# A change to a kernel

A Trainium2 kernel in raw Bass. Each change is traced through the code before it is run; then its result is given, and at the end why.

## The inputs

From the reference program:

~~~python
kernel_name = 'mk_vit_tower_cls_d1_tok_img768_r4_ca2e52'
~~~

The reference program's inputs, by name, type and shape:

~~~text
x: float32 [16, 3, 128, 128]
cls_tok: float32 [1, 1, 192]
L0_tok_pl_w: float32 [192, 3, 16, 16]
L0_tok_pl_b: float32 [192]
L0_tok_pl_dw: float32 [192, 1, 3, 3]
L0_tok_pl_pw: float32 [192, 192, 1, 1]
L0_tok_pl_pwb: float32 [192]
L0_tok_pg_w1: float32 [192, 768, 1, 1]
L0_tok_pg_b1: float32 [192]
L0_tok_pg_dw: float32 [192, 1, 3, 3]
L0_tok_pg_pw: float32 [192, 192, 1, 1]
L0_tok_pg_pwb: float32 [192]
L0_tok_pg_w2: float32 [192, 192, 1, 1]
L0_tok_pg_b2: float32 [192]
L0_tok_alpha: float32 [1, 192, 1, 1]
L0_tok_f1_dw: float32 [192, 1, 3, 3]
L0_tok_f1_pw: float32 [192, 192, 1, 1]
L0_tok_f1_pwb: float32 [192]
L0_tok_f2_dw: float32 [192, 1, 3, 3]
L0_tok_f2_pw: float32 [192, 192, 1, 1]
L0_tok_f2_pwb: float32 [192]
L0_tok_f3_dw: float32 [192, 1, 3, 3]
L0_tok_f3_pw: float32 [192, 192, 1, 1]
L0_tok_f3_pwb: float32 [192]
L0_tok_ln_g: float32 [192]
L0_tok_ln_b: float32 [192]
L0_tok_cls: float32 [1, 1, 192]
L0_attn_gamma: float32 [192]
L0_attn_beta: float32 [192]
L0_attn_w_qkv: float32 [2304, 192]
L0_attn_w_out: float32 [192, 768]
L0_attn_b_out: float32 [192]
L0_attn_sparsity: float32 []
L0_ffn_router_w: float32 [8, 192]
L0_ffn_Wg: float32 [8, 768, 192]
L0_ffn_Wu: float32 [8, 768, 192]
L0_ffn_Wd: float32 [8, 192, 768]
~~~

## The kernel

This version passes the check below. Parts that the changes do not touch are left out, as marked.

~~~python
from contextlib import ExitStack
import concourse.bass as bass
from concourse import mybir
F32 = mybir.dt.float32
F32R = mybir.dt.float32r
BF16 = mybir.dt.bfloat16
I32 = mybir.dt.int32
U32 = mybir.dt.uint32
ALU = mybir.AluOpType
ACT = mybir.ActivationFunctionType
AX = mybir.AxisListType
B, C, IMG, PATCH = 16, 3, 128, 16
G = IMG // PATCH
S = G * G
D = 192
HD = D // 2
NP_ = B * S
NT = NP_ + 2 * B
BH = B // 2
HALF = NP_ // 2
KC = C * PATCH * PATCH // 128
HEADS, DH = 12, 64
INNER = HEADS * DH
KEYS = S + 2
TT = 9
E, HID = 8, 4 * D
HC = HID // 128
EPS = 1e-5
ROWS = [128] * 8 + [NT - NP_]
FREE0, FREE1 = 16512, 229344
PL_B, PL_PWB, PG_B1, PG_PWB, PG_B2, ALPHA, F1_PWB, F2_PWB = range(8)
F3_PWB, LN_G, LN_B, GAMMA, BETA, B_OUT, CLS0, CLS1 = range(8)
DW_PL, DW_PG, DW_F1, DW_F2, DW_F3 = range(5)
PW_PL, PW_PG, PW_G2, PW_F1, PW_F2, PW_F3 = range(6)
BLOCKS = [(0, 3, 384), (3, 3, 384), (6, 3, NT - 768)]
def build_tower(nc, patches, plw, w1t, haar, ident_d, vecs_d, dws_d, pws_d, rows_d, sparsity, wqkv_d, wout_d,
                router_d, iota_d, wgu_d, wd_d, out):
    ctx = ExitStack()
    with ctx:
        o_scr = nc.dram_tensor("o_scratch", (NT, INNER), F32, kind="Internal").ap()
        plan = {}
        def place(zone, name, shape, dt):
            n = 1
            for k in shape[1:]:
                n *= k
            n *= 2 if dt == BF16 else 4
            at = (plan[zone] + 31) // 32 * 32
            plan[zone] = at + n
            assert plan[zone] <= FREE1, (name, plan[zone])
            return nc.alloc_sbuf_tensor_at(name, list(shape), dt, offset=at)
        def sem(name):
            return ctx.enter_context(nc.semaphore(name))
        def due(v):
            return not (isinstance(v, int) and v <= 0)
        plan["kept"] = FREE0
        ident = place("kept", "ident", [128, 128], F32)
        ones = place("kept", "ones", [128, 128], F32)
        rows = place("kept", "rows", [128, 6, D], F32)
        H = place("kept", "H", [128, TT, D], F32)
        vecs = place("kept", "vecs", [HD, 8, 2], F32)
        dws = place("kept", "dws", [HD, 2, 5, 9], F32)
        router = place("kept", "router", [128, 2, E], F32)
        iota = place("kept", "iota", [128, E], F32)
        gate = place("kept", "gate", [HD, 4, 2], F32)
        bn = place("kept", "bn", [128, TT, 6], F32)
        mv = place("kept", "mv", [128, TT, 2], F32)
        rstd = place("kept", "rstd", [128, 4, TT], F32)
        wsum = place("kept", "wsum", [128, 2, 96], F32)
        wabs = place("kept", "wabs", [128, 2], F32)
        wscale = place("kept", "wscale", [128, 8], F32)
        qrank = place("kept", "qrank", [128, 4], F32)
        thr = place("kept", "thr", [128, TT], I32)
        cand = place("kept", "cand", [128, TT], I32)
        biti = place("kept", "biti", [128, TT], I32)
        bitf = place("kept", "bitf", [128, TT], F32)
        hitb = place("kept", "hitb", [128, TT], I32)
        cnt = place("kept", "cnt", [128, TT], F32)
        junk = place("kept", "junk", [128, 2, INNER], BF16)
        logit = place("kept", "logit", [128, TT, E], F32)
        top8 = place("kept", "top8", [128, TT, 8], F32)
        idx8 = place("kept", "idx8", [128, TT, 8], U32)
        idxf = place("kept", "idxf", [128, TT, 2], F32)
        topw = place("kept", "topw", [128, 4, TT], F32)
        wsel = place("kept", "wsel", [128, 2, TT, E], F32)
        wE = place("kept", "wE", [128, TT, E], F32)
        Tqkv = place("kept", "Tqkv", [HD, 2, 3 * INNER], F32R)
        Tout = place("kept", "Tout", [128, HC, D], F32R)
        W0 = plan["kept"]
# ... lines 89 to 101 left out
        pws = place("tok", "pws", [HD, 6, 2, D], F32)
        wq_raw = place("tok", "wq_raw", [HD, 2, 3 * INNER], F32)
        wo_raw = place("tok", "wo_raw", [128, HC, D], F32)
        neg1 = place("tok", "neg1", [128, 3 * INNER], F32)
        plan["att"] = W0
        Z = place("att", "Z", [128, TT, D], F32)
        AB = place("att", "AB", [128, TT, D], F32)
        XH = place("att", "XH", [HD, 2, NT], F32R)
        XL = place("att", "XL", [HD, 2, NT], F32R)
        QKT = place("att", "QKT", [128, 12, NT], F32)
# ... lines 112 to 120 left out
        O = place("att", "O", [128, TT, INNER], F32)
        plan["out"] = W0
        OA = place("out", "OA", [128, TT, INNER], F32)
        OH = place("out", "OH", [128, HC, NT], F32R)
        OL = place("out", "OL", [128, HC, NT], F32R)
# ... lines 126 to 130 left out
        X6 = place("moe", "X6", [128, TT, 256], F32)
        XFh = place("moe", "XFh", [128, 2, NT], F32R)
        XFl = place("moe", "XFl", [128, 2, NT], F32R)
        raw_b = place("moe", "raw_b", [128, 2 * HID], F32)
        raw_d = place("moe", "raw_d", [128, HC, D], F32)
# ... lines 136 to 144 left out
        PS = ctx.enter_context(nc.psum_tensor("PS", [128, 8, 512], F32))
# ... lines 146 to 151 left out
        pads_zero, h8_zero = sem("pads_zero"), sem("h8_zero")
        fold_done, fold_copied = sem("fold_done"), sem("fold_copied")
        tanh_done, gate_done = sem("tanh_done"), sem("gate_done")
        job_done, job_copied = sem("job_done"), sem("job_copied")
        tap_done, mix_done = sem("tap_done"), sem("mix_done")
        wsum_ready, wmean_ready, wmean_read = sem("wsum_ready"), sem("wmean_ready"), sem("wmean_read")
        dve_done = sem("dve_done")
        var_ready, std_ready = sem("var_ready"), sem("std_ready")
        abs_in, abs_done = sem("abs_in"), sem("abs_done")
        sel1_step, sel2_step = sem("sel1_step"), sem("sel2_step")
        masked1, xT_done, xh_done, xl_done = (sem(n) for n in ("masked1", "xT_done", "xh_done", "xl_done"))
        qk_done, qk_copied_a, qk_copied_d = sem("qk_done"), sem("qk_copied_a"), sem("qk_copied_d")
        qkb_ready, xb_ready = sem("qkb_ready"), sem("xb_ready")
        scores_done, v_done, pT_done, pv_done = (sem(n) for n in ("scores_done", "v_done", "pT_done", "pv_done"))
        max_done, shifted, exp_done = sem("max_done"), sem("shifted"), sem("exp_done")
        pT_copied, v_copied, recip_done, o_ready = (sem(n) for n in ("pT_copied", "v_copied", "recip_done", "o_ready"))
        o_stored = [sem("o_stored0"), sem("o_stored1")]
        masked2, oT_done, oh_done, ol_done = (sem(n) for n in ("masked2", "oT_done", "oh_done", "ol_done"))
        proj_done, proj_added = sem("proj_done"), sem("proj_added")
# ... lines 171 to 178 left out
        JOBS = [("loc", 0), ("loc", 1), ("g", 0), ("g", 1), (PW_PL, 0), (PW_PL, 1), (PW_PG, 0), (PW_PG, 1),
                (PW_G2, 0), (PW_G2, 1), (PW_F1, 0), (PW_F1, 1), (PW_F2, 0), (PW_F2, 1), (PW_F3, 0), (PW_F3, 1)]
        DWS = [(DW_PL, 0), (DW_PL, 1), (DW_PG, 0), (DW_PG, 1), (DW_F1, 0), (DW_F1, 1), (DW_F2, 0), (DW_F2, 1),
# ... lines 182 to 185 left out
        def window(pad, m, h, dy, dx):
            return pad[:, m, h, dy:dy + G, dx:dx + G, :].rearrange("p y x b -> p y (x b)")
        def inside(pad, m, h):
            return window(pad, m, h, 1, 1)
        def cols(t, m, h):
            return t[:, m, h * HALF:(h + 1) * HALF].rearrange("p (y n) -> p y n", y=G)
        def slot(h):
            return h % 2 * (HEADS // 2) + h // 2
        def patch_rows(b):
            return bass.DynSlice(b + (b // BH) * (HALF - BH), S, step=BH)
        def batch_cols(t, b):
            return t[:, :, patch_rows(b)], t[:, :, NP_:NT].rearrange("p c (k b) -> p c k b", k=2)[:, :, :, bass.ts(b, 1)]
        def moe_columns(n):
            t0, nt, w = BLOCKS[n]
            return slice(t0 * 128, t0 * 128 + w)
        @block.sync
        def _(sp):
# ... lines 203 to 207 left out
            def store_o(b, r):
                sp.wait_ge(o_ready, b + 1)
                sp.dma_start(o_scr[patch_rows(b), :], o_b[r][0:S].rearrange("p h d -> p (h d)")).then_inc(o_stored[r], 16)
                sp.dma_start(o_scr[NP_:NT, :].rearrange("(k b) n -> k b n", k=2)[:, bass.ts(b, 1), :],
                             o_b[r][S:KEYS].rearrange("p h d -> p (h d)").unsqueeze(1)).then_inc(o_stored[r], 16)
            with sp.Fori(0, B // 2) as j:
                store_o(2 * j, 0)
# ... lines 215 to 217 left out
            for t in range(TT):
                sp.dma_start(O[0:ROWS[t], t, :], o_scr[t * 128:t * 128 + ROWS[t], :]).then_inc(l_o[t], 16)
            sp.wait_ge(xfl_done, TT)
            def load_expert(e):
                if due(3 * e):
                    sp.wait_ge(w_lo, 3 * e)
                sp.dma_start(raw_a[:], wgu_d[bass.ts(e, 1), 0:128, :].rearrange("e p n -> (e p) n")).then_inc(l_exp, 16)
                for half in range(2):
                    sp.dma_start(raw_b[64 * half:64 * half + 64, :],
                                 wgu_d[bass.ts(e, 1), 128:D, :].rearrange("e p n -> (e p) n")).then_inc(l_exp, 16)
                sp.dma_start(raw_d[:], wd_d[bass.ts(e, 1)].rearrange("e p c n -> (e p) c n")).then_inc(l_exp, 16)
# ... lines 229 to 240 left out
        def _(pool):
# ... lines 242 to 245 left out
            pool.dma_start(rows[:], rows_d[0:6, :].partition_broadcast(128)).then_inc(l_rows, 16)
            pool.dma_start(qrank[:, 0:1], sparsity.partition_broadcast(128)).then_inc(l_small, 16)
            pool.dma_start(iota[:], iota_d).then_inc(l_small, 16)
            pool.dma_start(router[:, 0, :], router_d[0:128, :]).then_inc(l_small, 16)
            pool.dma_start(router[0:64, 1, :], router_d[128:D, :]).then_inc(l_small, 16)
# ... lines 251 to 253 left out
            def x_copies(b, r):
                if due(b - 1):
                    pool.wait_ge(v_done, b - 1)
                for src, dst in ((XH, xh_b[r]), (XL, xl_b[r])):
                    a, c = batch_cols(src.bitcast(F32), b)
                    pool.tensor_copy(dst[:, :, 0:S], a)
                    last = pool.tensor_copy(dst[:, :, S:KEYS].unsqueeze(3), c)
                last.then_inc(xb_ready, 1)
# ... lines 262 to 268 left out
            def rests(e, r):
                pool.wait_ge(w_hi, 3 * (e + 1))
                if not (isinstance(e, int) and e < 2):
                    if due(TT * (e - 1)):
                        pool.wait_ge(down_done, TT * (e - 1))
                pool.tensor_tensor(Wl[r][:], raw_a[:], Wh[r].bitcast(F32)[:], ALU.subtract).then_inc(w_lo, 1)
                pool.wait_ge(w_lo, 3 * e + 1)
                pool.tensor_tensor(Wm[r][64:128, :], raw_b[64:128, :], Wm[r].bitcast(F32)[64:128, :],
                                   ALU.subtract).then_inc(w_lo, 1)
                pool.wait_ge(w_lo, 3 * e + 2)
                pool.tensor_tensor(Dl_[r][:], raw_d[:], Dh_[r].bitcast(F32)[:], ALU.subtract).then_inc(w_lo, 1)
            rests(0, 0)
            rests(1, 1)
# ... lines 282 to 285 left out
        def _(act):
# ... lines 287 to 299 left out
            for j, (kind, h) in enumerate(JOBS[:14]):
# ... lines 301 to 303 left out
                for m in range(2):
# ... lines 305 to 307 left out
                    bias = {"loc": PL_B, "g": PG_B1, PW_PL: PL_PWB, PW_PG: PG_PWB, PW_F1: F1_PWB, PW_F2: F2_PWB}.get(kind)
                    bias = gate[:, 3, m:m + 1] if bias is None else vecs[:, bias, m:m + 1]
                    if kind == "loc":
                        ins = act.activation(inside(padA, m, h), psv, ACT.Gelu, bias=bias)
# ... lines 312 to 322 left out
                        ins = act.activation(t1[:, m, c], ps, ACT.Relu, bias=bias)
                ins.then_inc(job_copied, 1)
            def sqrt(n):
                if due(n):
                    act.wait_ge(var_ready, n)
                act.activation(rstd[:, 1, :], rstd[:, 0, :], ACT.Sqrt).then_inc(std_ready, 1)
            for n in range(3):
                sqrt(n + 1)
            act.wait_ge(abs_in, 1)
            act.activation(AB[:], Z[:], ACT.Abs).then_inc(abs_done, 1)
            for n in range(6):
                g, c = n // 2, n % 2
                w = 512 if g < 2 else 32
                act.wait_ge(xT_done, n + 1)
                act.activation(XH[:, c, 512 * g:512 * g + w], PS[0:HD, 3 * c + g, 0:w], ACT.Copy).then_inc(xh_done, 1)
            for q in range(0, 36, 2):
                act.wait_ge(qk_done, q + 1)
                act.activation(QKT[:, q // 3, 352 * (q % 3):352 * (q % 3) + 352], PS[:, (6 + q) % 8, 0:352],
                               ACT.Copy).then_inc(qk_copied_a, 1)
            def copy_pT(b):
                act.wait_ge(pT_done, b + 1)
                if due(b):
                    act.wait_ge(pv_done, b)
                act.activation(pT_sb[:].rearrange("p (k h) n -> p k h n", k=2),
                               PS[0:KEYS, 4:6, 0:6 * KEYS].rearrange("p k (h n) -> p k h n", h=6),
                               ACT.Copy).then_inc(pT_copied, 1)
            def copy_v(b, r):
                act.wait_ge(v_done, b + 1)
                if due(b - 1):
                    act.wait_ge(pv_done, b - 1)
                act.activation(v_b[r][:, :, 0:DH].rearrange("p (k h) d -> p k h d", k=2),
                               PS[0:KEYS, 2:4, 0:384].rearrange("p k (h d) -> p k h d", h=6),
                               ACT.Copy).then_inc(v_copied, 1)
            def exp(b, r):
                act.wait_ge(shifted, b + 1)
                if due(b - 1):
                    act.wait_ge(pT_done, b - 1)
                act.activation(p_sb[r][:], s_sb[:], ACT.Exp, scale=wscale[0:KEYS, 4:5]).then_inc(exp_done, 1)
# ... lines 361 to 364 left out
            exp(1, 1)
            with act.Fori(1, B // 2) as j:
                for k in range(2):
                    copy_pT(2 * j + (k - 1))
                    copy_v(2 * j + k, k)
                    exp(2 * j + k, k)
            copy_pT(B - 1)
            for t in range(TT):
                act.wait_ge(l_o[t], 16)
                act.activation(OA[0:ROWS[t], t, :], O[0:ROWS[t], t, :], ACT.Abs).then_inc(abs_done, 1)
            for t in range(TT):
                act.wait_ge(oT_done, t + 1)
                act.activation(OH[:, :, t * 128:t * 128 + ROWS[t]].rearrange("p (k c) n -> p k c n", k=2),
                               PS[:, 2 * (t % 3):2 * (t % 3) + 2, 0:384].rearrange("p k (c n) -> p k c n", c=3)[:, :, :, 0:ROWS[t]],
                               ACT.Copy).then_inc(oh_done, 1)
            sqrt(4)
            for t in range(TT):
                act.wait_ge(xfT_done, t + 1)
                act.activation(XFh[:, :, t * 128:t * 128 + ROWS[t]],
                               PS[:, t % 4, 0:256].rearrange("p (c n) -> p c n", c=2)[:, :, 0:ROWS[t]],
                               ACT.Copy).then_inc(xfh_done, 1)
            act.wait_ge(diff_ready, 1)
            act.activation(topw[:, 1, :], topw[:, 0, :], ACT.Exp).then_inc(exp2_done, 1)
            def highs(e, r):
                act.wait_ge(l_exp, 64 * (e + 1))
                if not (isinstance(e, int) and e < 2):
                    if due(TT * (e - 1)):
                        act.wait_ge(down_done, TT * (e - 1))
                act.activation(Wh[r][:], raw_a[:], ACT.Copy).then_inc(w_hi, 1)
                act.activation(Wm[r][:], raw_b[:], ACT.Copy).then_inc(w_hi, 1)
                act.activation(Dh_[r][:], raw_d[:], ACT.Copy).then_inc(w_hi, 1)
# ... lines 396 to 430 left out
        def _(pe):
# ... lines 432 to 439 left out
            for j, (kind, h) in enumerate(JOBS):
# ... lines 441 to 473 left out
                        for k in range(2):
                            mm = pe.matmul(PS[0:HD, b0 + m, :], pws[:, kind, k, m * HD:m * HD + HD], src[:, k, c],
                                           start=(k == 0), stop=(k == 1))
                mm.then_inc(job_done, 1)
                if j == 0:
                    pe.wait_ge(wsum_ready, 2)
                    pe.wait_ge(fold_copied, 4)
                    pe.matmul(PS[:, 7, 0:1], ones[0:HD, :], wabs[0:HD, 0:1], start=True, stop=True)
                    pe.matmul(PS[:, 7, 1:2], ones[:, :], wabs[:, 1:2], start=True, stop=True).then_inc(wmean_ready, 1)
            pe.wait_ge(l_ident, 16)
            for g in range(3):
                for c in range(2):
                    for t in range(4 * g, min(4 * g + 4, TT)):
                        pe.wait_ge(masked1, t + 1)
                        tr = pe.transpose(PS[0:HD, 3 * c + g, (t % 4) * 128:(t % 4) * 128 + ROWS[t]],
                                          Z[0:ROWS[t], t, c * HD:c * HD + HD], ident[0:ROWS[t], 0:ROWS[t]])
                    tr.then_inc(xT_done, 1)
            pe.wait_ge(xh_done, 6)
            pe.wait_ge(xl_done, 6)
            for q in range(36):
# ... lines 494 to 496 left out
                for c in range(2):
                    for x in (XH, XL):
                        mm = pe.matmul(PS[:, (6 + q) % 8, 0:352], Tqkv[:, c, 128 * m:128 * m + 128],
                                       x[:, c, 352 * n:352 * n + 352], start=(c == 0 and x is XH), stop=(c == 1 and x is XL))
                mm.then_inc(qk_done, 1)
            def scores(b, r):
                pe.wait_ge(qkb_ready, b + 1)
                if due(b):
                    pe.wait_ge(shifted, b)
                for h in range(HEADS):
                    p = 64 * (h % 2)
                    mm = pe.matmul(PS[0:KEYS, h % 2, (h // 2) * KEYS:(h // 2 + 1) * KEYS],
                                   qk_b[r][p:p + 64, h // 2, :], qk_b[r][p:p + 64, 6 + h // 2, :],
                                   start=True, stop=True)
                mm.then_inc(scores_done, 1)
            def values(b, r):
                pe.wait_ge(xb_ready, b + 1)
                if due(b):
                    pe.wait_ge(v_copied, b)
                for k in range(2):
                    for c in range(2):
                        for x in (xh_b, xl_b):
                            mm = pe.matmul(PS[0:KEYS, 2 + k, 0:384], x[r][:, c, :],
                                           Tqkv[:, c, 2 * INNER + 384 * k:2 * INNER + 384 * k + 384],
                                           start=(c == 0 and x is xh_b), stop=(c == 1 and x is xl_b))
                mm.then_inc(v_done, 1)
            def transposed(b, r):
                pe.wait_ge(exp_done, b + 1)
                if due(b):
                    pe.wait_ge(pT_copied, b)
                for h in range(HEADS):
                    tr = pe.transpose(PS[0:KEYS, 4 + h // 6, (h % 6) * KEYS:(h % 6 + 1) * KEYS], p_sb[r][:, h, :],
                                      ident[0:KEYS, 0:KEYS])
                tr.then_inc(pT_done, 1)
            def weighted(b, r):
                pe.wait_ge(pT_copied, b + 1)
                pe.wait_ge(v_copied, b + 1)
                if due(b):
                    pe.wait_ge(o_ready, b)
                for h in range(HEADS):
                    mm = pe.matmul(PS[0:KEYS, 6 + h // 6, (h % 6) * (DH + 1):(h % 6 + 1) * (DH + 1)], pT_sb[:, slot(h), :],
                                   v_b[r][:, h, :], start=True, stop=True)
                mm.then_inc(pv_done, 1)
# ... lines 540 to 546 left out
            weighted(0, 0)
            with pe.Fori(1, B // 2) as j:
                for k in range(2):
                    scores(2 * j + k, k)
# ... lines 551 to 556 left out
            def turn_o(t):
                pe.wait_ge(masked2, t + 1)
                if due(t - 2):
                    pe.wait_ge(ol_done, t - 2)
                for c in range(HC):
                    tr = pe.transpose(PS[:, 2 * (t % 3) + c // 3, (c % 3) * 128:(c % 3) * 128 + ROWS[t]],
                                      O[0:ROWS[t], t, 128 * c:128 * c + 128], ident[0:ROWS[t], 0:ROWS[t]])
                tr.then_inc(oT_done, 1)
            def project(t):
                pe.wait_ge(oh_done, t + 1)
                pe.wait_ge(ol_done, t + 1)
                if due(t - 1):
                    pe.wait_ge(proj_added, t - 1)
                for c in range(HC):
                    for x in (OH, OL):
                        mm = pe.matmul(PS[0:ROWS[t], 6 + t % 2, 0:D], x[:, c, t * 128:t * 128 + ROWS[t]], Tout[:, c, :],
                                       start=(c == 0 and x is OH), stop=(c == HC - 1 and x is OL))
                mm.then_inc(proj_done, 1)
            turn_o(0)
            turn_o(1)
            for t in range(TT):
                if t + 2 < TT:
                    turn_o(t + 2)
                project(t)
            pe.wait_ge(x6_ready, 1)
            for t in range(TT):
                if due(t - 3):
                    pe.wait_ge(xfl_done, t - 3)
                for c in range(2):
                    tr = pe.transpose(PS[:, t % 4, 128 * c:128 * c + ROWS[t]], X6[0:ROWS[t], t, 128 * c:128 * c + 128],
                                      ident[0:ROWS[t], 0:ROWS[t]])
                tr.then_inc(xfT_done, 1)
            pe.wait_ge(xfl_done, TT)
            pe.wait_ge(xfh_done, TT)
            pe.wait_ge(l_small, 64)
            for t in range(TT):
                for c, p in ((0, 128), (1, 64)):
                    for x in (XFh, XFl):
                        mm = pe.matmul(PS[0:ROWS[t], 4, E * t:E * t + E],
                                       x.bitcast(F32)[0:p, c, t * 128:t * 128 + ROWS[t]], router[0:p, c, :],
                                       start=(c == 0 and x is XFh), stop=(c == 1 and x is XFl))
            mm.then_inc(logits_done, 1)
            def gate_up(e2, k):
# ... lines 600 to 618 left out
            def down(e2, k):
# ... lines 620 to 623 left out
                for i in range(3):
                    t = t0 + i
                    d = 3 * k + i
                    if not (isinstance(e2, int) and e2 == 0 and d < 2):
                        if due(18 * e2 + d - 1):
                            pe.wait_ge(down_added, 18 * e2 + d - 1)
                    cs = slice(128 * i, 128 * i + ROWS[t])
                    ps = PS[0:ROWS[t], 6 + d % 2, 0:D]
                    for m in range(HC):
                        pe.matmul(ps, hH[k % 2][:, m, cs], Dh_[r][:, m, :], start=(m == 0), stop=False)
# ... lines 634 to 636 left out
            def pe_pair(e2):
                gate_up(e2, 0)
                for k in range(1, 6):
                    gate_up(e2, k)
                    down(e2, k - 1)
                down(e2, 5)
            pe_pair(0)
            with pe.Fori(1, E // 2) as e2:
                pe_pair(e2)
        @block.vector
        def _(dve):
            count = [0]
            def link(ins):
                count[0] += 1
                ins.then_inc(dve_done, 1)
                dve.wait_ge(dve_done, count[0])
            link(dve.memset(ones[:], 1.0))
            link(dve.memset(wabs[:], 0.0))
            dve.wait_ge(l_wqkv, 16)
            link(dve.tensor_reduce(wsum[0:HD, 0, :], wq_raw[:].rearrange("p c (a n) -> p (c a) n", n=48), AX.X, ALU.add,
                                   apply_absolute_value=True))
            dve.tensor_reduce(wabs[0:HD, 0:1], wsum[0:HD, 0, :], AX.X, ALU.add).then_inc(wsum_ready, 1)
            dve.wait_ge(l_wout, 16)
            link(dve.tensor_reduce(wsum[:, 1, 0:24], wo_raw[:].rearrange("p c (a n) -> p (c a) n", n=48), AX.X, ALU.add,
                                   apply_absolute_value=True))
            dve.tensor_reduce(wabs[:, 1:2], wsum[:, 1, 0:24], AX.X, ALU.add).then_inc(wsum_ready, 1)
            dve.wait_ge(tanh_done, 1)
            dve.tensor_scalar(gate[:, 1, :], gate[:, 0, :], 1.0, 0.5, ALU.add, ALU.mult).then_inc(gate_done, 1)
            dve.wait_ge(gate_done, 1)
            dve.tensor_scalar(gate[:, 2, :], gate[:, 1, :], -1.0, 1.0, ALU.mult, ALU.add).then_inc(gate_done, 1)
            dve.tensor_tensor(gate[:, 3, :], gate[:, 1, :], vecs[:, PG_B2, :], ALU.mult).then_inc(gate_done, 1)
            dve.wait_ge(wmean_ready, 1)
            dve.tensor_scalar(wscale[:, 0:1], PS[:, 7, 0:1], 1.0 / (3 * INNER * D), None, ALU.mult).then_inc(wmean_read, 1)
            dve.tensor_scalar(wscale[:, 1:2], PS[:, 7, 1:2], 1.0 / (INNER * D), None, ALU.mult).then_inc(wmean_read, 1)
            dve.wait_ge(wmean_read, 2)
            link(dve.tensor_scalar(wscale[:, 2:4], wscale[:, 0:2], 1e-8, 0.5, ALU.add, ALU.mult))
            link(dve.scalar_tensor_tensor(wscale[:, 4:5], wscale[:, 0:1], wscale[:, 0:1], wscale[:, 0:1],
                                          ALU.mult, ALU.bypass))
            link(dve.tensor_scalar(wscale[:, 4:5], wscale[:, 4:5], float(DH) ** -0.5, None, ALU.mult))
            link(dve.tensor_tensor(wscale[:, 5:6], wscale[:, 0:1], wscale[:, 1:2], ALU.mult))
            link(dve.tensor_scalar(wscale[:, 6:8], wscale[:, 2:4], -1.0, None, ALU.mult))
            for c in range(2):
                link(dve.tensor_scalar(neg1[0:HD, :], wq_raw[:, c, :], wscale[0:HD, 6:7], None, ALU.is_lt))
                link(dve.scalar_tensor_tensor(Tqkv[:, c, :], wq_raw[:, c, :], wscale[0:HD, 2:3], neg1[0:HD, :],
                                              ALU.is_gt, ALU.subtract))
            flat = wo_raw[:].rearrange("p c n -> p (c n)")
            link(dve.tensor_scalar(neg1[:, 0:HC * D], flat, wscale[:, 7:8], None, ALU.is_lt))
            link(dve.scalar_tensor_tensor(Tout[:].rearrange("p c n -> p (c n)"), flat, wscale[:, 3:4],
                                          neg1[:, 0:HC * D], ALU.is_gt, ALU.subtract))
# ... lines 686 to 704 left out
            for h in range(2):
                dve.wait_ge(job_copied, 9 + h)
                for m in range(2):
                    c = slice(h * HALF, (h + 1) * HALF)
                    dve.scalar_tensor_tensor(inside(padA, m, h), cols(loc, m, h), gate[:, 2, m:m + 1], cols(t1, m, h),
                                             ALU.mult, ALU.add).then_inc(mix_done, 1)
                dve.wait_ge(mix_done, 2 * h + 2)
                dve.wait_ge(job_done, 5 + h)
# ... lines 713 to 717 left out
            for h in range(2):
                dve.wait_ge(job_copied, 13 + h)
                for m in range(2):
                    dve.tensor_tensor(inside(padA, m, h), cols(loc, m, h), cols(t1, m, h), ALU.add).then_inc(mix_done, 1)
                dve.wait_ge(mix_done, 6 + 2 * h)
                dve.wait_ge(job_done, 11 + h)
                depthwise(8 + h)
            dve.wait_ge(l_rows, 16)
            def row(n, k):
                return rows[:, n, :].unsqueeze(1).to_broadcast([128, k, D])
            for h in range(2):
                dve.wait_ge(job_done, 15 + h)
                for k in range(2):
                    t = 4 * h + 2 * k
                    link(dve.tensor_tensor(H[:, t:t + 2, :], PS[:, 2 * (2 + h) + k, 0:2 * D].rearrange("p (t d) -> p t d", t=2),
                                           row(F3_PWB, 2), ALU.add))
            n_ln = [0]
            def norm(src, dst, nt):
                for t in range(nt):
                    ins = dve.bn_stats(bn[:, t, :], src[:, t, 0:D])
                link(ins)
                for t in range(nt):
                    ins = dve.bn_aggr(mv[:, t, :], bn[:, t, :])
                link(ins)
                n_ln[0] += 1
                dve.tensor_scalar(rstd[:, 0, 0:nt], mv[:, 0:nt, 1], EPS, None, ALU.add).then_inc(var_ready, 1)
                dve.wait_ge(std_ready, n_ln[0])
                link(dve.reciprocal(rstd[:, 2, 0:nt], rstd[:, 1, 0:nt]))
                link(dve.tensor_tensor(rstd[:, 3, 0:nt], rstd[:, 2, 0:nt], rstd[:, 2, 0:nt], ALU.mult))
                link(dve.tensor_tensor(rstd[:, 3, 0:nt], rstd[:, 3, 0:nt], rstd[:, 0, 0:nt], ALU.mult))
                link(dve.tensor_scalar(rstd[:, 3, 0:nt], rstd[:, 3, 0:nt], -0.5, 1.5, ALU.mult, ALU.add))
                link(dve.tensor_tensor(rstd[:, 2, 0:nt], rstd[:, 2, 0:nt], rstd[:, 3, 0:nt], ALU.mult))
                for t in range(nt):
                    ins = dve.tensor_scalar(dst[:, t, 0:D], src[:, t, 0:D], mv[:, t, 0:1], rstd[:, 2, t:t + 1],
                                            ALU.subtract, ALU.mult)
                link(ins)
            link(dve.memset(rstd[:], 1.0))
            norm(H, H, 8)
            link(dve.tensor_tensor(H[:, 0:8, :], H[:, 0:8, :], row(LN_G, 8), ALU.mult))
            link(dve.tensor_tensor(H[:, 0:8, :], H[:, 0:8, :], row(LN_B, 8), ALU.add))
            dve.wait_ge(l_cls, 32)
            norm(H, Z, TT)
            norm(Z, Z, TT)
            link(dve.tensor_tensor(Z[:], Z[:], row(GAMMA, TT), ALU.mult))
            dve.tensor_tensor(Z[:], Z[:], row(BETA, TT), ALU.add).then_inc(abs_in, 1)
            dve.wait_ge(l_small, 64)
            for k, n in ((1, D), (2, INNER)):
                link(dve.tensor_scalar(qrank[:, k:k + 1], qrank[:, 0:1], float(n - 1), None, ALU.mult))
                link(dve.tensor_scalar(qrank[:, k:k + 1], qrank[:, k:k + 1], -1.0, float(n - 1), ALU.mult, ALU.add))
            def select(step, mag, n, k):
                link(dve.memset(thr[:], 0))
                link(dve.memset(bitf[:], float(1 << 30)))
                with dve.Fori(0, 31) as i:
                    base = 14 * i
                    dve.tensor_copy(biti[:], bitf[:]).then_inc(step, 1)
                    dve.wait_ge(step, base + 1)
                    dve.tensor_tensor(cand[:], thr[:], biti[:], ALU.bitwise_or).then_inc(step, 1)
                    dve.wait_ge(step, base + 2)
                    for t in range(TT):
                        if t >= 2:
                            dve.wait_ge(step, base + t + 1)
                        dve.tensor_scalar(junk[0:ROWS[t], t % 2, 0:n], mag[0:ROWS[t], t, :],
                                          cand.bitcast(F32)[0:ROWS[t], t:t + 1], None, ALU.is_ge, ALU.add,
                                          accum_out=cnt[0:ROWS[t], t:t + 1]).then_inc(step, 1)
                    dve.wait_ge(step, base + 11)
                    dve.scalar_tensor_tensor(hitb[:], cnt[:], qrank[:, k:k + 1], bitf[:], ALU.is_gt, ALU.mult).then_inc(step, 1)
                    dve.wait_ge(step, base + 12)
                    dve.tensor_tensor(thr[:], thr[:], hitb[:], ALU.bitwise_or).then_inc(step, 1)
                    dve.tensor_scalar(bitf[:], bitf[:], 0.5, None, ALU.mult).then_inc(step, 1)
                    dve.wait_ge(step, base + 14)
            link(dve.memset(cnt[:], 0.0))
            dve.wait_ge(abs_done, 1)
            select(sel1_step, AB, D, 1)
            for t in range(TT):
                dve.scalar_tensor_tensor(Z[:, t, :], AB[:, t, :], thr.bitcast(F32)[:, t:t + 1], Z[:, t, :],
                                         ALU.is_ge, ALU.mult).then_inc(masked1, 1)
            for n in range(6):
                g, c = n // 2, n % 2
                w = 512 if g < 2 else 32
                dve.wait_ge(xh_done, n + 1)
                dve.tensor_tensor(XL[:, c, 512 * g:512 * g + w], PS[0:HD, 3 * c + g, 0:w],
                                  XH.bitcast(F32)[:, c, 512 * g:512 * g + w], ALU.subtract).then_inc(xl_done, 1)
            link(dve.tensor_tensor(H[:], H[:], row(B_OUT, TT), ALU.add))
            for r in range(2):
                link(dve.memset(v_b[r][:, :, DH:DH + 1], 1.0))
# ... lines 803 to 808 left out
            def qk_copies(b, r):
                if due(b - 1):
                    dve.wait_ge(scores_done, b - 1)
                a, c = batch_cols(QKT, b)
                dve.tensor_copy(qk_b[r][:, :, 0:S], a)
                dve.tensor_copy(qk_b[r][:, :, S:KEYS].unsqueeze(3), c).then_inc(qkb_ready, 1)
            def shift(b):
                dve.wait_ge(scores_done, b + 1)
                sc = PS[0:KEYS, 0:2, 0:6 * KEYS].rearrange("p k (h n) -> p k h n", h=6)
                m = mx[:, 0, :].rearrange("p (k h) -> p k h", k=2)
                dve.tensor_reduce(m, sc, AX.X, ALU.max).then_inc(max_done, 1)
                dve.wait_ge(max_done, b + 1)
                if due(b):
                    dve.wait_ge(exp_done, b)
                dve.tensor_tensor(s_sb[:].rearrange("p (k h) n -> p k h n", k=2), sc,
                                  m.unsqueeze(3).to_broadcast([KEYS, 2, 6, KEYS]), ALU.subtract).then_inc(shifted, 1)
            def normalize(b, r):
                dve.wait_ge(pv_done, b + 1)
                pv = PS[0:KEYS, 6:8, 0:6 * (DH + 1)].rearrange("p k (h d) -> p k h d", h=6)
                rc = mx[:, 1, :].rearrange("p (k h) -> p k h", k=2)
                dve.reciprocal(rc.unsqueeze(3), pv[:, :, :, DH:DH + 1]).then_inc(recip_done, 1)
                dve.wait_ge(recip_done, b + 1)
                if not (isinstance(b, int) and b < 2):
                    if due(16 * b - 16 * r):
                        dve.wait_ge(o_stored[r], 16 * b - 16 * r)
                dve.tensor_tensor(o_b[r][:].rearrange("p (k h) d -> p k h d", k=2), pv[:, :, :, 0:DH],
                                  rc.unsqueeze(3).to_broadcast([KEYS, 2, 6, DH]), ALU.mult).then_inc(o_ready, 1)
            qk_copies(0, 0)
            qk_copies(1, 1)
# ... lines 838 to 840 left out
            normalize(0, 0)
            with dve.Fori(1, B // 2 - 1) as j:
                for k in range(2):
                    qk_copies(2 * j + k + 1, 1 - k)
                    shift(2 * j + k)
                    normalize(2 * j + (k - 1), 1 - k)
            qk_copies(B - 1, 1)
            shift(B - 2)
            normalize(B - 3, 1)
            shift(B - 1)
            normalize(B - 2, 0)
            normalize(B - 1, 1)
            dve.wait_ge(abs_done, 1 + TT)
            select(sel2_step, OA, INNER, 2)
            for t in range(TT):
                p = ROWS[t]
                dve.scalar_tensor_tensor(O[0:p, t, :], OA[0:p, t, :], thr.bitcast(F32)[0:p, t:t + 1], O[0:p, t, :],
                                         ALU.is_ge, ALU.mult).then_inc(masked2, 1)
            def rest_o(t):
                dve.wait_ge(oh_done, t + 1)
                cs = slice(t * 128, t * 128 + ROWS[t])
                dve.tensor_tensor(OL[:, :, cs].rearrange("p (k c) n -> p k c n", k=2),
                                  PS[:, 2 * (t % 3):2 * (t % 3) + 2, 0:384].rearrange("p k (c n) -> p k c n", c=3)[:, :, :, 0:ROWS[t]],
                                  OH.bitcast(F32)[:, :, cs].rearrange("p (k c) n -> p k c n", k=2),
                                  ALU.subtract).then_inc(ol_done, 1)
            def add_projection(t):
                p = ROWS[t]
                dve.wait_ge(proj_done, t + 1)
                dve.scalar_tensor_tensor(H[0:p, t, :], PS[0:p, 6 + t % 2, 0:D], wscale[0:p, 5:6], H[0:p, t, :],
                                         ALU.mult, ALU.add).then_inc(proj_added, 1)
            rest_o(0)
            for t in range(TT):
# ... lines 873 to 878 left out
            for t in range(TT):
                dve.wait_ge(xfh_done, t + 1)
                cs = slice(t * 128, t * 128 + ROWS[t])
                dve.tensor_tensor(XFl[:, :, cs], PS[:, t % 4, 0:256].rearrange("p (c n) -> p c n", c=2)[:, :, 0:ROWS[t]],
                                  XFh.bitcast(F32)[:, :, cs], ALU.subtract).then_inc(xfl_done, 1)
            link(dve.memset(logit[:, 8, :], 0.0))
            dve.wait_ge(logits_done, 1)
# ... lines 886 to 892 left out
            link(ins)
            dve.tensor_tensor(topw[:, 0, :], top8[:, :, 1], top8[:, :, 0], ALU.subtract).then_inc(diff_ready, 1)
            link(dve.tensor_copy(idxf[:], idx8[:, :, 0:2]))
            dve.wait_ge(exp2_done, 1)
# ... lines 897 to 905 left out
            def hidden(e2, k):
                w = BLOCKS[k % 3][2]
                for m in range(HC + 1):
# ... lines 909 to 916 left out
                    if m > 0:
                        i = 6 * k + m - 1
                        dve.wait_ge(hh_done, 36 * e2 + i + 1)
                        dve.tensor_tensor(hL[k % 2][:, m - 1, 0:w], hp[(m - 1) % 2][:, 0:w],
                                          hH[k % 2].bitcast(F32)[:, m - 1, 0:w], ALU.subtract).then_inc(hl_done, 1)
            def add_down(e2, k):
                n = k % 3
                for i in range(3):
# ... lines 925 to 933 left out
                    dve.scalar_tensor_tensor(H[0:p, t, :], PS[0:p, 6 + d % 2, 0:D], w, H[0:p, t, :], ALU.mult,
                                             ALU.add).then_inc(down_added, 1)
            def dve_pair(e2):
                hidden(e2, 0)
                for k in range(1, 6):
                    hidden(e2, k)
                    add_down(e2, k - 1)
                add_down(e2, 5)
# ... lines 942 to 944 left out
def haar_matrix(np):
    one = np.array([[1.0, 1.0], [1.0, -1.0]])
    k = np.arange(256)
    m = np.ones((256, 256))
    for level in range(4):
        band = k >> 2 * (3 - level) & 3
        y, x = k // 16 >> level & 1, k % 16 >> level & 1
        m *= one[band >> 1][:, x] * one[band & 1][:, y]
    return m / 16
def kernel(**inputs):
# ... lines 955 to 967 left out
    arrays = {
# ... lines 969 to 982 left out
        "iota": c(np.tile(np.arange(E, dtype=np.float32), (128, 1))),
# ... lines 984 to 987 left out
    args = [nc.dram_tensor(k, v.shape, mybir.dt.from_np(v.dtype), kind="ExternalInput").ap() for k, v in arrays.items()]
    args.append(nc.dram_tensor("out", (B, KEYS, D), F32, kind="ExternalOutput").ap())
# ... lines 990 to 993 left out
~~~

## The check

Each version is built for the chip and then run in the instruction-level simulator with its race detector on. The run must end, and the outputs must be finite and agree with the reference within bounds. A version can fail by a data race, a semaphore race, a deadlock, NaN or inf, wrong values, a read of memory that it has not written, or a refusal by the build. The simulator fills memory that was never written with NaN and refuses most reads of bytes that still belong to an earlier tile.

## Change 1, to the kernel above

~~~diff
--- before.py
+++ after.py
@@ -26,6 +26,7 @@
 E, HID = 8, 4 * D
 HC = HID // 128
 EPS = 1e-5
+PASSES = 5
 ROWS = [128] * 8 + [NT - NP_]
 FREE0, FREE1 = 16512, 229344
 PL_B, PL_PWB, PG_B1, PG_PWB, PG_B2, ALPHA, F1_PWB, F2_PWB = range(8)
@@ -60,6 +61,7 @@
         vecs = place("kept", "vecs", [HD, 8, 2], F32)
         dws = place("kept", "dws", [HD, 2, 5, 9], F32)
         router = place("kept", "router", [128, 2, E], F32)
+        below = place("kept", "below", [128, 2, INNER], F32)
         iota = place("kept", "iota", [128, E], F32)
         gate = place("kept", "gate", [HD, 4, 2], F32)
         bn = place("kept", "bn", [128, TT, 6], F32)
@@ -68,13 +70,21 @@
         wsum = place("kept", "wsum", [128, 2, 96], F32)
         wabs = place("kept", "wabs", [128, 2], F32)
         wscale = place("kept", "wscale", [128, 8], F32)
-        qrank = place("kept", "qrank", [128, 4], F32)
+        qrank = place("kept", "qrank", [128, 5], F32)
         thr = place("kept", "thr", [128, TT], I32)
         cand = place("kept", "cand", [128, TT], I32)
         biti = place("kept", "biti", [128, TT], I32)
         bitf = place("kept", "bitf", [128, TT], F32)
         hitb = place("kept", "hitb", [128, TT], I32)
         cnt = place("kept", "cnt", [128, TT], F32)
+        asum = place("kept", "asum", [128, TT], F32)
+        lev = place("kept", "lev", [128, TT], F32)
+        inv = place("kept", "inv", [128, TT], F32)
+        err = place("kept", "err", [128, TT], F32)
+        work = place("kept", "work", [128, 4, TT], F32)
+        far = place("kept", "far", [128, 1], F32)
+        far_i = place("kept", "far_i", [128, 1], I32)
+        pick = place("kept", "pick", [128, TT, 8], F32)
         junk = place("kept", "junk", [128, 2, INNER], BF16)
         logit = place("kept", "logit", [128, TT, E], F32)
         top8 = place("kept", "top8", [128, TT, 8], F32)
@@ -158,7 +168,9 @@
         dve_done = sem("dve_done")
         var_ready, std_ready = sem("var_ready"), sem("std_ready")
         abs_in, abs_done = sem("abs_in"), sem("abs_done")
-        sel1_step, sel2_step = sem("sel1_step"), sem("sel2_step")
+        asum_set, far_ready, far_summed, below_done = (sem(n) for n in ("asum_set", "far_ready", "far_summed", "below_done"))
+        count_done = [[sem(f"count_done{w}{p}") for p in range(PASSES)] for w in range(2)]
+        bit_step = [sem("bit_step0"), sem("bit_step1")]
         masked1, xT_done, xh_done, xl_done = (sem(n) for n in ("masked1", "xT_done", "xh_done", "xl_done"))
         qk_done, qk_copied_a, qk_copied_d = sem("qk_done"), sem("qk_copied_a"), sem("qk_copied_d")
         qkb_ready, xb_ready = sem("qkb_ready"), sem("xb_ready")
@@ -329,7 +341,10 @@
             for n in range(3):
                 sqrt(n + 1)
             act.wait_ge(abs_in, 1)
-            act.activation(AB[:], Z[:], ACT.Abs).then_inc(abs_done, 1)
+            act.wait_ge(asum_set, 1)
+            for t in range(TT):
+                act.activation(AB[0:ROWS[t], t, :], Z[0:ROWS[t], t, :], ACT.Abs,
+                               accum_out=asum[0:ROWS[t], t:t + 1]).then_inc(abs_done, 1)
             for n in range(6):
                 g, c = n // 2, n % 2
                 w = 512 if g < 2 else 32
@@ -371,7 +386,8 @@
             copy_pT(B - 1)
             for t in range(TT):
                 act.wait_ge(l_o[t], 16)
-                act.activation(OA[0:ROWS[t], t, :], O[0:ROWS[t], t, :], ACT.Abs).then_inc(abs_done, 1)
+                act.activation(OA[0:ROWS[t], t, :], O[0:ROWS[t], t, :], ACT.Abs,
+                               accum_out=asum[0:ROWS[t], t:t + 1]).then_inc(abs_done, 1)
             for t in range(TT):
                 act.wait_ge(oT_done, t + 1)
                 act.activation(OH[:, :, t * 128:t * 128 + ROWS[t]].rearrange("p (k c) n -> p k c n", k=2),
@@ -480,6 +496,10 @@
                     pe.wait_ge(fold_copied, 4)
                     pe.matmul(PS[:, 7, 0:1], ones[0:HD, :], wabs[0:HD, 0:1], start=True, stop=True)
                     pe.matmul(PS[:, 7, 1:2], ones[:, :], wabs[:, 1:2], start=True, stop=True).then_inc(wmean_ready, 1)
+            def sum_far(which):
+                pe.wait_ge(far_ready, which + 1)
+                pe.matmul(PS[:, 0, 0:1], ones[:], far[:], start=True, stop=True).then_inc(far_summed, 1)
+            sum_far(0)
             pe.wait_ge(l_ident, 16)
             for g in range(3):
                 for c in range(2):
@@ -572,6 +592,7 @@
                         mm = pe.matmul(PS[0:ROWS[t], 6 + t % 2, 0:D], x[:, c, t * 128:t * 128 + ROWS[t]], Tout[:, c, :],
                                        start=(c == 0 and x is OH), stop=(c == HC - 1 and x is OL))
                 mm.then_inc(proj_done, 1)
+            sum_far(1)
             turn_o(0)
             turn_o(1)
             for t in range(TT):
@@ -651,6 +672,7 @@
                 ins.then_inc(dve_done, 1)
                 dve.wait_ge(dve_done, count[0])
             link(dve.memset(ones[:], 1.0))
+            dve.memset(asum[:], 1.0).then_inc(asum_set, 1)
             link(dve.memset(wabs[:], 0.0))
             dve.wait_ge(l_wqkv, 16)
             link(dve.tensor_reduce(wsum[0:HD, 0, :], wq_raw[:].rearrange("p c (a n) -> p (c a) n", n=48), AX.X, ALU.add,
@@ -752,6 +774,8 @@
                                             ALU.subtract, ALU.mult)
                 link(ins)
             link(dve.memset(rstd[:], 1.0))
+            link(dve.memset(cnt[:], 0.0))
+            link(dve.memset(top8[:], 0.0))
             norm(H, H, 8)
             link(dve.tensor_tensor(H[:, 0:8, :], H[:, 0:8, :], row(LN_G, 8), ALU.mult))
             link(dve.tensor_tensor(H[:, 0:8, :], H[:, 0:8, :], row(LN_B, 8), ALU.add))
@@ -764,32 +788,79 @@
             for k, n in ((1, D), (2, INNER)):
                 link(dve.tensor_scalar(qrank[:, k:k + 1], qrank[:, 0:1], float(n - 1), None, ALU.mult))
                 link(dve.tensor_scalar(qrank[:, k:k + 1], qrank[:, k:k + 1], -1.0, float(n - 1), ALU.mult, ALU.add))
-            def select(step, mag, n, k):
-                link(dve.memset(thr[:], 0))
-                link(dve.memset(bitf[:], float(1 << 30)))
+                link(dve.tensor_scalar(qrank[:, 2 + k:3 + k], qrank[:, k:k + 1], 4.0, None, ALU.subtract))
+            def count_all(step, base, mag, n, level):
+                for t in range(TT):
+                    if t >= 2:
+                        dve.wait_ge(step, base + t - 1)
+                    dve.tensor_scalar(junk[0:ROWS[t], t % 2, 0:n], mag[0:ROWS[t], t, :], level[0:ROWS[t], t:t + 1],
+                                      None, ALU.is_ge, ALU.add, accum_out=cnt[0:ROWS[t], t:t + 1]).then_inc(step, 1)
+                dve.wait_ge(step, base + TT)
+            def select_by_bits(step, mag, n, k):
+                dve.memset(thr[:], 0).then_inc(step, 1)
+                dve.memset(bitf[:], float(1 << 30)).then_inc(step, 1)
+                dve.wait_ge(step, 2)
                 with dve.Fori(0, 31) as i:
-                    base = 14 * i
+                    base = 14 * i + 2
                     dve.tensor_copy(biti[:], bitf[:]).then_inc(step, 1)
                     dve.wait_ge(step, base + 1)
                     dve.tensor_tensor(cand[:], thr[:], biti[:], ALU.bitwise_or).then_inc(step, 1)
                     dve.wait_ge(step, base + 2)
-                    for t in range(TT):
-                        if t >= 2:
-                            dve.wait_ge(step, base + t + 1)
-                        dve.tensor_scalar(junk[0:ROWS[t], t % 2, 0:n], mag[0:ROWS[t], t, :],
-                                          cand.bitcast(F32)[0:ROWS[t], t:t + 1], None, ALU.is_ge, ALU.add,
-                                          accum_out=cnt[0:ROWS[t], t:t + 1]).then_inc(step, 1)
-                    dve.wait_ge(step, base + 11)
+                    count_all(step, base + 2, mag, n, cand.bitcast(F32))
                     dve.scalar_tensor_tensor(hitb[:], cnt[:], qrank[:, k:k + 1], bitf[:], ALU.is_gt, ALU.mult).then_inc(step, 1)
                     dve.wait_ge(step, base + 12)
                     dve.tensor_tensor(thr[:], thr[:], hitb[:], ALU.bitwise_or).then_inc(step, 1)
                     dve.tensor_scalar(bitf[:], bitf[:], 0.5, None, ALU.mult).then_inc(step, 1)
                     dve.wait_ge(step, base + 14)
-            link(dve.memset(cnt[:], 0.0))
-            dve.wait_ge(abs_done, 1)
-            select(sel1_step, AB, D, 1)
-            for t in range(TT):
-                dve.scalar_tensor_tensor(Z[:, t, :], AB[:, t, :], thr.bitcast(F32)[:, t:t + 1], Z[:, t, :],
+            def select(which, mag, n, k, start, slope):
+                link(dve.tensor_scalar(lev[:], asum[:], qrank[:, 0:1], start / n, ALU.mult, ALU.mult))
+                link(dve.tensor_scalar(inv[:], asum[:], 1.0 / (n * n * slope), None, ALU.mult))
+                for p in range(PASSES):
+                    if p:
+                        link(dve.tensor_tensor(work[:, 1], err[:], inv[:], ALU.mult))
+                        link(dve.tensor_tensor(work[:, 1], work[:, 1], work[:, 0], ALU.mult))
+                        link(dve.tensor_tensor(lev[:], lev[:], work[:, 1], ALU.add))
+                    step = count_done[which][p]
+                    count_all(step, 0, mag, n, lev)
+                    if p:
+                        link(dve.tensor_copy(work[:, 2], err[:]))
+                    link(dve.tensor_scalar(err[:], cnt[:], qrank[:, 2 + k:3 + k], None, ALU.subtract))
+                    link(dve.tensor_tensor(work[:, 3], err[:], err[:], ALU.mult))
+                    link(dve.tensor_scalar(work[:, 0], work[:, 3], 16.0, None, ALU.is_ge))
+                    if p and p < PASSES - 1:
+                        link(dve.tensor_tensor(work[:, 2], work[:, 2], err[:], ALU.subtract))
+                        link(dve.tensor_tensor(work[:, 1], work[:, 1], work[:, 2], ALU.mult))
+                        link(dve.scalar_tensor_tensor(work[:, 1], inv[:], 30.0, work[:, 1], ALU.mult, ALU.add))
+                        link(dve.tensor_tensor(work[:, 2], work[:, 2], work[:, 2], ALU.mult))
+                        link(dve.tensor_scalar(work[:, 2], work[:, 2], 30.0, None, ALU.add))
+                        link(dve.reciprocal(work[:, 2], work[:, 2]))
+                        link(dve.tensor_tensor(inv[:], work[:, 1], work[:, 2], ALU.mult))
+                link(dve.memset(work[32:64, 0, 8:9], 0.0))
+                link(dve.memset(work[64:128, 0, 8:9], 0.0))
+                dve.tensor_reduce(far[:, 0:1], work[:, 0], AX.X, ALU.add).then_inc(far_ready, 1)
+                for t in range(TT):
+                    p = ROWS[t]
+                    dve.scalar_tensor_tensor(below[0:p, t % 2, 0:n], mag[0:p, t, :], lev[0:p, t:t + 1], mag[0:p, t, :],
+                                             ALU.is_lt, ALU.mult).then_inc(below_done, 1)
+                    dve.wait_ge(below_done, 2 * TT * which + 2 * t + 1)
+                    dve.max(top8[0:p, t, :], below[0:p, t % 2, 0:n]).then_inc(below_done, 1)
+                    dve.wait_ge(below_done, 2 * TT * which + 2 * t + 2)
+                link(dve.tensor_scalar(work[:, 1], cnt[:], qrank[:, k:k + 1], -1.0, ALU.subtract, ALU.mult))
+                link(dve.tensor_tensor(pick[:], iota[:].unsqueeze(1).to_broadcast([128, TT, 8]),
+                                       work[:, 1].unsqueeze(2).to_broadcast([128, TT, 8]), ALU.is_gt))
+                link(dve.scalar_tensor_tensor(pick[:].rearrange("p t e -> p (t e)"), pick[:].rearrange("p t e -> p (t e)"),
+                                              3e38, top8[:].rearrange("p t e -> p (t e)"), ALU.mult, ALU.add))
+                link(dve.tensor_reduce(thr.bitcast(F32)[:], pick[:], AX.X, ALU.min))
+                dve.wait_ge(far_summed, which + 1)
+                link(dve.tensor_copy(far_i[0:1, :], PS[0:1, 0, 0:1]))
+                left = dve.value_load(far_i[0:1, 0:1], min_val=0, max_val=NT)
+                with dve.If(left > 0):
+                    select_by_bits(bit_step[which], mag, n, k)
+            dve.wait_ge(abs_done, TT)
+            select(0, AB, D, 1, 1.43, 0.566)
+            for t in range(TT):
+                p = ROWS[t]
+                dve.scalar_tensor_tensor(Z[0:p, t, :], AB[0:p, t, :], thr.bitcast(F32)[0:p, t:t + 1], Z[0:p, t, :],
                                          ALU.is_ge, ALU.mult).then_inc(masked1, 1)
             for n in range(6):
                 g, c = n // 2, n % 2
@@ -850,8 +921,8 @@
             shift(B - 1)
             normalize(B - 2, 0)
             normalize(B - 1, 1)
-            dve.wait_ge(abs_done, 1 + TT)
-            select(sel2_step, OA, INNER, 2)
+            dve.wait_ge(abs_done, 2 * TT)
+            select(1, OA, INNER, 2, 1.74, 0.489)
             for t in range(TT):
                 p = ROWS[t]
                 dve.scalar_tensor_tensor(O[0:p, t, :], OA[0:p, t, :], thr.bitcast(F32)[0:p, t:t + 1], O[0:p, t, :],
~~~

### Trace

1. Hunks in order.
- `PASSES = 5`.
- New "kept" tensors: `below` [128,2,768] F32, `qrank` widened to 5, `asum`, `lev`, `inv`, `err`, `work`, `far`, `far_i`, `pick`. `W0` and every zone above it move up.
- Semaphores: `asum_set`, `far_ready`, `far_summed`, `below_done`, ten `count_done`, two `bit_step`, replacing `sel1_step`, `sel2_step`.
- ACT: first Abs becomes nine per-tile calls with `accum_out=asum`, after `asum_set`. Second Abs gains `accum_out`.
- PE: `sum_far` writes `PS[:, 0, 0:1]`, after the jobs and before `turn_o(0)`.
- DVE: `asum` memset, earlier `cnt` memset, new `top8` memset, `qrank[:, 3:5]`, `count_all`, `select_by_bits`, new `select`, masking cut to `ROWS[t]`, `abs_done` waits 9 and 18.

2. Space. Growth per partition: `below` 6144, four [128,9] tensors at 64 padded = 256, `work` 160, `far` and `far_i` 64, `pick` 288: about 6912 bytes. The "att" zone holds `Z` 6912, `AB` 6912, `XH` and `XL` 8448 each, `QKT` 50688, `O` 27648, plus lines left out. Most lines of the "tok", "att" and "moe" zones are left out, so the totals against `FREE1` cannot be formed. The "out" zone shows 27648 + 2×25344 = 78336 above a `W0` near 56 KB, far below 229344. Semaphores grow by 16 − 2 = 14; the Trainium skill (Trainium Kernel Development and Optimization) gives 256 per core.

3. `abs_done`. Nine increments, then nine more; DVE waits 9 and 18. Does the second Abs overwrite `asum` while `select(0)` reads it? Those reads are the first two linked instructions. The chain `masked1` → attention → `o_ready` → stores → `l_o[t]` precedes the second write. Is the second `asum` write ordered after the first on ACT? `abs_done >= 9` is seen by DVE before `masked1`, so the same chain covers it. `asum_set` orders the memset before the first write. Whether `accum_out` overwrites or adds to the 1.0 only shifts the starting level and the step scale `inv`.

4. Written bytes. `ROWS[8]` = 1056 − 1024 = 32. `AB[32:128, 8]` is now unwritten; every reader (`count_all`, `below`, masking) slices `0:ROWS[t]`. Full-partition reads: `asum` (memset 1.0), `cnt` (0), `top8` (0) are all preset. `work[:, 0]` and `err` are written at p=0 before p=1 reads them; `work[:, 1]` is first written from `err`, `inv`; `work[:, 2]` by the copy at p=1; `work[:, 3]` each pass. `iota` and `qrank[:, 0]` sit behind `l_small >= 64`. `far[:, 0:1]` is the whole tensor. The transposes read `Z[0:ROWS[t]]` only.

5. Finite values in the dead rows (32..127, tile 8). `cnt` = 0, so err = −(q−4), constant; its difference is 0, `inv` = 30·inv/30, and `lev` drifts by finite steps. The denominators are d² + 30 ≥ 30 everywhere. For `pick`: work1 = q > 7 gives a zero mask and a result of 0; otherwise 3e38 + top8 stays below fp32 max 3.4e38.

6. `count_all` counts. With base 0: t=2 waits 1 (t=0 wrote `junk` slot 0), t=8 waits 7 (t=6), end waits 9. Each pass owns its semaphore. In `select_by_bits`, trip 0: memsets 1, 2; base = 2; copy 3, or 4; `count_all` base 4: t=2 waits 5, end 13; `hitb` 14 = base+12; two more give 16 = base+14. Trip 1 base 16 matches; trip 30 ends at 436 = 422+14. Every awaited increment comes from the one in-order DVE queue. The two increments awaited together (2, base+14) are waited at their full sum.

7. `below_done`. which=0: t=0 waits 1, 2; t=8 waits 17, 18. which=1: 19 to 36. `top8` is complete before `pick` reads it. `dve.max` reads SBUF rows of 192 or 768 elements and writes 8 columns.

8. `far` path. `work[:, 0]` is written under `link`, both memsets are linked, and the reduce raises `far_ready`. The memsets cover 32 partitions from 32 and 64 from 64, both quadrant starts. Is the unlinked reduce ordered before later writers of `work`? The next write is `work[:, 1]`, other bytes, after `below_done` waits on later DVE instructions. Is `far` rewritten at which=1 while PE reads it? DVE waited `far_summed >= 1` earlier.

9. Bank 0, first use. `sum_far(0)` follows `far_ready >= 1`, raised after DVE passed `job_done >= 16` and `job_copied >= 14`, so ACT's job reads are finished; the final `H` adds read banks 4 to 7, linked. DVE reads `PS[0:1, 0, 0:1]` after `far_summed`, under `link`. The next PE write to bank 0 is the transpose for c=0, g=0, behind `masked1 >= 1`, raised after that linked read. No overlap remains.

10. Bank 0, second use. The last attention reader of banks 0:2 is `shift(B-1)`, ahead of `far_ready` 2 on DVE. ACT reads banks 2 to 5 in attention. `turn_o(0)` writes banks 0,1 behind `masked2 >= 1`, after the linked copy. Deadlock? PE waits `far_ready` 2 only after `weighted(B-1)`, and DVE raises it before waiting `far_summed`; at which=0 PE has finished all jobs DVE needs.

11. Values. The old search returns the largest v with count(≥v) > q, the (⌊q⌋+1)-th largest. New: err = cnt − (q−4); "near" is err² < 16, so q−8 < cnt < q. The element wanted has index j = ⌊q⌋ − cnt among those below `lev`, descending. The mask `iota > q − cnt` removes e > q−cnt, so the minimum falls on e = ⌊q − cnt⌋. With q−cnt in (0,8), e lies in 0..7. Example: q = 95.5, cnt = 92: e = 3, rank 96 = ⌊q⌋+1. The final flag uses the last pass's `cnt` and `lev`, with no update after. `below` zeroes elements ≥ `lev`, and magnitudes are nonnegative.

12. Fallback. Any far live row makes the sum positive (at most 1056 = `max_val`), and `select_by_bits` recomputes all `thr` exactly. Could a live row go non-finite? Steps are products of bounded finite numbers over four updates. `link` is not used inside the `If`, so `dve_done` counts stay unconditional; `bit_step[which]` is used only inside. After the loop, `wait_ge(step, base+14)` orders `thr` before masking; without it, the linked reduce does. `value_load` follows the linked copy of `far_i`. The Trainium skill does not say how `value_load` or a loop inside `If` lowers.

13. Neighbours and removed waits. The old `abs_done >= 1` and the `cnt` memset both have replacements. The router's later `top8` writes follow the linked `pick` read. Two-input DVE operands all start at partition 0; the copy to `far_i` has one PSUM input, and the matmul has one fp32 column like `wmean`, with `start=True` and a 4-byte output.

14. Weighing. No printed line gives a race, a count mismatch or an unwritten read. The riskiest new access is the `sum_far` write and DVE read of bank 0, closed by `far_summed` and by the linked copy ahead of `masked1`/`masked2`. Open risks, ranked: zone overflow from 6.9 KB growth, a refusal around `value_load`/`If`, both undecidable from printed lines. The forecast is a pass.

Verdict before the run: it passes the check (chance of passing: 66 in 100).

### Result

The version passed the check.

## Why change 1 passed

A near version read memory that it had not written, or went out of bounds:

~~~text
RuntimeError: Attempt to read data for sbuf tensor AB_107 (id: 64) accessed memory that's potentially conflicting with
  - patch_90 (line 51, 
~~~

From that version to this one:

~~~diff
--- before.py
+++ after.py
@@ -860,5 +860,6 @@
             select(0, AB, D, 1, 1.43, 0.566)
             for t in range(TT):
-                dve.scalar_tensor_tensor(Z[:, t, :], AB[:, t, :], thr.bitcast(F32)[:, t:t + 1], Z[:, t, :],
+                p = ROWS[t]
+                dve.scalar_tensor_tensor(Z[0:p, t, :], AB[0:p, t, :], thr.bitcast(F32)[0:p, t:t + 1], Z[0:p, t, :],
                                          ALU.is_ge, ALU.mult).then_inc(masked1, 1)
             for n in range(6):
~~~

The weak place is `AB` in tile 8. The old `act.activation(AB[:], Z[:], ACT.Abs)` wrote all 128 partitions, which protected the old mask line `AB[:, t, :]`. The new Abs writes `AB[0:ROWS[t], t, :]`, and `ROWS[8]` = 1056 − 1024 = 32. Partitions 32 to 127 of that tile are never written under the name `AB`.

The "att" zone starts at `plan["att"] = W0` and reuses earlier bytes. The deciding rule comes from the check and its message: most reads of bytes that still belong to an earlier tensor are refused. The near version kept `AB[:, t, :]`, and the message names a read of `AB_107` conflicting with `patch_90`. The message gives no instruction or tile; the mask line is the only difference, and `ROWS[t]` is 128 for every other tile, so the refused read is the one at t = 8. The placement of `patch` is left out.

`p = ROWS[t]` with `AB[0:p, t, :]` limits the read to written rows, as `count_all` and the `below` line do. The full-height reads of `asum`, `cnt` and `top8` are covered by memsets. On a chip, the wide read would only let stale values decide the mask in `Z[32:128, 8]`, which the transposes of `Z[0:ROWS[t], ...]` skip (not run).

The trace in hindsight. The forecast was right. Step 4 decided it, checking each reader of `AB` against `ROWS[8]` = 32; step 14 ranked bank 0 above that risk.

Step 2 is false in "`W0` near 56 KB": the printed "kept" tensors end at 66368 bytes, and 66368 + 78336 = 144704 still fits.

Step 10 is incomplete in "ACT reads banks 2 to 5 in attention": that holds for `copy_pT` and `copy_v`, but the `QKT` copies before them read `(6 + q) % 8` for even q, banks 6, 0, 2, 4. Their order before `sum_far(1)` still holds: on ACT they come before the second `Abs` calls, and DVE waits `abs_done, 2 * TT` before it raises `far_ready` to 2.

The result settles the zone space and the build of `value_load` and `If`. It does not show whether `select_by_bits` executed.

To carry over. When a whole-tensor write becomes per-tile writes cut to `ROWS[t]`, check every later reader of that tensor for the same cut or a covering memset, above all where its zone reuses an earlier tensor's bytes.
